# A change to a kernel

A Trainium2 kernel in raw Bass. Each change is traced through the code before it is run; then its result is given, and at the end why.

## The inputs

From the reference program:

~~~python
kernel_name = 'mk_flamingo_gated_d2_seqx_r8_786ae6'
~~~

The reference program's inputs, by name, type and shape:

~~~text
x: float32 [16, 56, 128]
ctx_1024: float32 [16, 1500, 128]
mask_BxS2_ff1: float32 [16, 1500]
mask_BxS2_if1: int32 [16, 1500]
g_xattn: float32 [2]
g_ffn: float32 [2]
L0_xattn_wq: float32 [128, 128]
L0_xattn_wk: float32 [128, 128]
L0_xattn_wv: float32 [128, 128]
L0_xattn_ln_gamma: float32 [128]
L0_xattn_ln_beta: float32 [128]
L0_xattn_dense_w: float32 [128, 128]
L0_xattn_dense_b: float32 [128]
L0_ffn_w_gate: float32 [512, 128]
L0_ffn_w_up: float32 [512, 128]
L0_ffn_w_down: float32 [128, 512]
L1_xattn_W_q: float32 [128, 128]
L1_xattn_b_q: float32 [128]
L1_xattn_W_k: float32 [128, 128]
L1_xattn_b_k: float32 [128]
L1_xattn_W_v: float32 [128, 128]
L1_xattn_b_v: float32 [128]
L1_xattn_W_o: float32 [128, 128]
L1_xattn_b_o: float32 [128]
L1_ffn_gate_w: float32 [8, 128]
L1_ffn_w1: float32 [512, 8, 128]
L1_ffn_b1: float32 [8, 512]
L1_ffn_w2: float32 [128, 8, 512]
L1_ffn_b2: float32 [8, 128]
~~~

## The kernel

This version passes the check below. Parts that the changes do not touch are left out, as marked.

~~~python
from contextlib import ExitStack
import concourse.bass as bass
from concourse import mybir
ALU = mybir.AluOpType
ACT = mybir.ActivationFunctionType
AX = mybir.AxisListType
F32 = mybir.dt.float32
BF16 = mybir.dt.bfloat16
I32 = mybir.dt.int32
B, S, D = 16, 56, 128
S2 = 1500
H, DK = 16, 8
T, TK = 12, 125
GT, NG = 4, 3
NT = B // 2
HALF = 64
ND = B * S // 128
COLS = NT * 128
INNER = 512
FC = INNER // 128
E = 8
# ... lines 22 to 26 left out
PAIRW = 2 * S
PW = 32
OTW = 64
# ... lines 30 to 32 left out
EPS_LN, EPS_IN = 1e-5, 1e-6
# ... lines 34 to 76 left out
    i, par = at
# ... lines 78 to 91 left out
    i, par = at
# ... lines 93 to 113 left out
    i, par = at
# ... lines 115 to 121 left out
def loads(b, par, n=1):
    return 8 * n * b + (16 - 8 * par) * n
# ... lines 124 to 135 left out
def build(nc, xh, ctxT, m0, m1, gates, rows, bq, bk, wkv0, wq0, dense0, wg0, wu0, wd0, wq1, wk1, wv1, wo1,
          gatew, w1, b1, w2, b2, bv, ident_in, hmask_in, hmask1_in, pmask_in,
          rank_in, out):
    with ExitStack() as ctx:
        def sb(name, shape, dt=F32):
            return ctx.enter_context(nc.sbuf_tensor(name, shape, dt))
        sems = {}
        def sem(name):
            if name not in sems:
                sems[name] = ctx.enter_context(nc.semaphore(name))
            return sems[name]
        x = sb("x", [128, NT, D])
        xn = sb("xn", [128, NT, D])
        t0 = sb("t0", [128, NT, D])
        att = sb("att", [128, NT, D])
        xT = sb("xT", [128, COLS])
        qT = sb("qT", [128, COLS])
        stats = sb("stats", [128, NT, 6])
        mv = sb("mv", [128, NT, 2])
        sd = sb("sd", [128, NT])
        rstd = sb("rstd", [128, NT])
        ident = sb("ident", [128, 128])
        identb = sb("identb", [128, 128], BF16)
        onesf = sb("onesf", [128, 128])
        hmask = sb("hmask", [128, H])
        hmask1 = sb("hmask1", [128, H])
# ... lines 162 to 165 left out
        eps_ln = sb("eps_ln", [128, 1])
        eps_in = sb("eps_in", [128, 1])
        gate_sb = sb("gate_sb", [128, 4])
        th = sb("th", [128, 4])
        row = sb("row", [128, 4, D])
        GAMMA, BETA, DENSE_B, B_O = range(4)
        gmask = sb("gmask", [128, D])
        bmask = sb("bmask", [128, D])
        wkv = sb("wkv", [128, 2, D])
        wkv_mean = sb("wkv_mean", [128, 2])
        wq0_sb = sb("wq0_sb", [128, D])
        dense_sb = sb("dense_sb", [128, D])
        bq_sb = sb("bq_sb", [128, 1])
        bk_sb = sb("bk_sb", [128, 1])
        wq1_sb = sb("wq1_sb", [128, D])
        wk1_sb = sb("wk1_sb", [128, D])
# ... lines 182 to 188 stand in the diff
        kscale = sb("kscale", [128, B * T])
        kbias = sb("kbias", [128, B * T])
        kept = sb("kept", [128, B])
        anykept = sb("anykept", [128, B])
        cT = [sb(f"cT{n}", [128, S2]) for n in range(2)]
        kvall = sb("kvall", [128, B, KVW])
        hbeta = sb("hbeta", [128, D])
        ks2 = sb("ks2", [128, 2])
        qk = xT
        ss = sb("ss", [128, 2, 2 * GT])
        sdk = sb("sdk", [128, 2, 2 * GT])
        rk = sb("rk", [128, 2, GT, 4])
        arena = sb("arena", [128, 8264])
        KN = arena[:, 0:3072].rearrange("p (s t d) -> p s t d", s=6, t=GT)
        VN = arena[:, 3072:6216].rearrange("p (s t d) -> p s t d", s=6, t=GT)
# ... lines 204 to 216 left out
        spare = sb("spare", [128, 1])
# ... lines 218 to 243 left out
        O = sb("O", [128, 2 * PAIRW])
        rden = sb("rden", [128, 4, 4])
        an = sb("an", [128, D])
        anT = sb("anT", [128, D])
        xe = sb("xe", [128, D])
        seen = sb("seen", [128, 1])
# ... lines 250 to 262 left out
        xd = t0[:, 0:ND, :]
        ps = ctx.enter_context(nc.psum_tensor("ps", [128, 8, 512], F32))
        ps2 = ps[:, :, :].rearrange("p b n -> p (b n)")
        def bank4(k):
            return ps2[:, 512 * k:512 * k + 1024].rearrange("p (t d) -> p t d", t=NT)
        def nd_place(t):
            return (2, KVW * t) if t < 2 else ((t - 2) // 3, KVW * ((t - 2) % 3))
        mixed = nc.dram_tensor("mixed", (B, H * S, DK), F32, kind="Internal").ap()
        x_flat = nc.dram_tensor("x_flat", (B * S, D), F32, kind="Internal").ap()
        pg_flat = nc.dram_tensor("pg_flat", (B * S, E), F32, kind="Internal").ap()
        block = ctx.enter_context(nc.Block())
        def bc(ap, n, shape):
            return ap.unsqueeze(n).broadcast_to(shape)
        def x_of(n):
# ... lines 277 to 288 stand in the diff
                if wait:
# ... lines 290 to 297 stand in the diff
            for dst, src in ((dense_sb[:], dense0), (wgu[:, 0, :], wg0), (wgu[:, 1, :], wu0), (wdn[:], wd0),
                             (mi[0:TK, :], m1), (hmask1[:], hmask1_in), (pmask[:], pmask_in),
                             (bv_sb[:], bv), (bq_sb[:], bq), (bk_sb[:], bk), (wq1_sb[:], wq1), (wk1_sb[:], wk1),
                             (wv1_sb[:], wv1), (wo1_sb[:], wo1), (rank[:], rank_in),
                             (gw_sb[:], gatew), (b2_sb[:], b2)):
                sp.dma_start(dst, src).then_inc(sem("late_in"), 16)
            for par in range(2):
                sp.wait_ge(sem("y_ready"), NG * (B - 1 + par))
                sp.dma_start(cT[par][:], ctxT[:, S2 * par:S2 * par + S2]).then_inc(sem(f"ctx1_in{par}"), 16)
            def mix_out(tiles, done):
                for i in tiles:
                    for par in range(2):
                        sp.dma_start(mixed[2 * i + par].rearrange("(h s) e -> s h e", h=H),
                                     att[HALF * par:HALF * par + S, i, :].rearrange("s (h e) -> s h e", h=H)
                                     ).then_inc(sem(done), 16)
            def mix_in(tiles, done):
                for par in range(2):
                    sp.dma_start(att[HALF * par:HALF * par + S, tiles, :],
                                 mixed.rearrange("(i two) (s j) e -> two s i (j e)", two=2, s=S)[par][:, tiles, :]
                                 ).then_inc(sem(done), 16)
# ... lines 318 to 325 left out
            def load_ctx1(at):
                w, par = 2 * at[0] + at[1], at[1]
                sp.wait_ge(sem("side_ready"), filled(prev(at), "V2"))
                sp.dma_start(cT[par][:], ctxT[:, bass.ds((w + 2) * S2, S2)]).then_inc(sem(f"ctx1_in{par}"), 16)
            def spread(rows, j):
                return rows[1 + j:128:STRIDE, :]
            def stack(b, par, first_pair):
                if first_pair:
                    sp.wait_ge(sem(f"ks{par}_ready"), 1 + par)
                else:
                    sp.wait_ge(sem("sc_ready"), T * (b - 1))
# ... lines 337 to 340 left out
                sp.wait_ge(sem("q_ready"), b + 1)
# ... lines 342 to 353 left out
            def experts(i):
                for par in range(2):
# ... lines 356 to 359 left out
                    sp.dma_start(w1_sb[par], w1[:, bass.ds(e * INNER, INNER)]).then_inc(sem(f"w1_in{par}"), 16)
                    sp.dma_start(b1_sb[par][:], b1[:, bass.ds(e * FC, FC)]).then_inc(sem(f"b1_in{par}"), 16)
                    if not first:
                        sp.wait_ge(sem("down_ready"), 2 * (e - 1))
                    sp.dma_start(w2_sb[par], w2[:, bass.ds(e * INNER, INNER)]).then_inc(sem(f"w2_in{par}"), 16)
            experts(0)
            for ready, count, src, flat, dst, name in (("e_var", NT, x, x_flat, xd, "xd"),
                                                       ("pg_ready", 1, pg, pg_flat, pgd[:], "pgd")):
                sp.wait_ge(sem(ready), count)
                for par in range(2):
                    sp.dma_start(flat.rearrange("(i two s) d -> two s i d", two=2, s=S)[par],
                                 src[HALF * par:HALF * par + S, :, :]).then_inc(sem(name + "_out"), 16)
                sp.wait_ge(sem(name + "_out"), 32)
                sp.dma_start(dst, flat.rearrange("(t p) d -> p t d", p=128)).then_inc(sem(name + "_in"), 16)
            with sp.Fori(1, E // 2) as i:
                experts(i)
            sp.wait_ge(sem("moe_done"), 2 * E)
            sp.dma_start(out.rearrange("b s d -> (b s) d").rearrange("(t p) d -> p t d", p=128),
                         xd).then_inc(sem("out_done"), 16)
            sp.wait_ge(sem("out_done"), 16)
# ... lines 380 to 413 stand in the diff
                    ins = nc.tensor.matmul(ps2[0:TK, 1024 * g + 256 * t:1024 * g + 256 * t + 256],
# ... lines 415 to 439 stand in the diff
                    bank, c = nd_place(t)
                    nc.tensor.matmul(ps[r:r + HALF, bank, c:c + KVW],
                                     qT[:, HALF * b:HALF * b + HALF], kvall[:, b, :], start=True, stop=True)
                    ins = nc.tensor.matmul(ps[r:r + HALF, bank, c:c + D],
                                           qk[:, HALF * b:HALF * b + HALF], hbeta[:], start=False, stop=True,
                                           skip_group_check=True)
                return ins
            def pair(i):
                first = isinstance(i, int) and i == 0
# ... lines 449 to 460 stand in the diff
            in_pairs(pe, pair, B // 2)
            def chain(at, unit, n, bank):
                def has_freed(earlier):
                    name, = names(n, earlier)
                    at0 = at if name in units(at) else prev(at)
                    if bank_of(at0, name) != bank:
# ... lines 467 to 469 left out
                psb = ps[:, bank, :].bitcast(BF16)
                if unit == "AT":
                    pe.wait_ge(sem("mix_in0" if n < 2 else "mix_in1"), 32)
                    return nc.tensor.transpose(ps[:, bank, 0:D], att[:, n, :], ident[:])
                if unit == "DE":
                    has_freed("AT")
                    return nc.tensor.matmul(ps[:, bank, 0:D], rowsT[:, z, :], dense_sb[:], start=True, stop=True)
                if unit == "XT":
                    pe.wait_ge(sem("xq_ready"), n + 1)
                    return nc.tensor.transpose(psb[:, 0:D], xqb[:, z, :], identb[:])
# ... lines 480 to 505 left out
            def fill(at, unit, b, par):
                bank = bank_of(at, unit)
# ... lines 508 to 510 left out
                if unit[0] == "K":
                    k = int(unit[1])
                    if k == 0:
                        if isinstance(b, int) and b == 0:
                            pe.wait_ge(sem("late_in"), LATE)
                        pe.wait_ge(sem(f"ctx1_in{par}"), loads(b, par))
# ... lines 517 to 544 left out
                elif unit == "OT":
                    pe.wait_ge(sem("o_ready"), b + 1)
                    wanted = ident[:].rearrange("p (q n) -> p q n", q=4)
                    for c in range(2):
                        for k in range(2):
                            lhs, at0 = O[:, PAIRW * c + S * k:PAIRW * c + S * k + S], OTW * (2 * c + k) + DK * (1 - k)
# ... lines 551 to 562 left out
            pe.wait_ge(sem("kv_read"), B)
# ... lines 564 to 588 left out
            def scores(at, t, k, first):
                b, par = 2 * at[0] + at[1], at[1]
                n = b * T + t
                if t == 0 and k == 0:
                    pe.wait_ge(sem(f"stacked{par}"), loads(b, par, 2 * STACK))
# ... lines 594 to 653 left out
            def up(e, par, first):
                pe.wait_ge(sem(f"w1_in{par}"), loads(e, par))
# ... lines 656 to 663 left out
            def down(e, par, first):
                pe.wait_ge(sem(f"w2_in{par}"), loads(e, par))
                pe.wait_ge(sem("h_ready"), 8 * e + 8)
                for k in range(2):
                    if not first:
                        pe.wait_ge(sem("moe_done"), 2 * e + k - 3)
                    for t in range(min(4, ND - 4 * k)):
                        for c in range(FC):
                            lhs = hT[:, par, c, 512 * k + 128 * t:512 * k + 128 * t + 128]
# ... lines 673 to 676 left out
            def second_biases():
                pe.wait_ge(sem("pgd_in"), 16)
                pe.wait_ge(sem("pg_ready"), 1)
                nc.tensor.transpose(ps[0:ND * E, 7, 0:128], pgd[:].rearrange("p t e -> p (t e)"),
                                    ident[:]).then_inc(sem("pgT_ps"), 1)
# ... lines 682 to 687 left out
            def pair2(i):
                fixed = isinstance(i, int)
                first, last = fixed and i == 0, fixed and i == E // 2 - 1
# ... lines 691 to 694 left out
                if not last:
                    up(2 * i + 2, 0, False)
                if first:
                    pe.wait_ge(sem("b2_done"), 1)
                down(2 * i + 1, 1, first)
# ... lines 700 to 720 stand in the diff
                if not (first_pair and k < 2):
                    act.wait_ge(sem("ss_ready"), n - 1)
                nc.scalar.activation(SQ[0:TK, k % 2, :], ps2[0:TK, 1024 * g:1024 * g + 1024], ACT.Square,
                                     scale=float(D) ** -0.5).then_inc(sem("sq_ready"), 1)
            def deviation(n, k):
                act.wait_ge(sem("ss_ready"), n + 1)
                nc.scalar.activation(sdk[0:TK, k % 2, :], ss[0:TK, k % 2, :], ACT.Sqrt,
                                     bias=eps_in[0:TK, :]).then_inc(sem("sdk_ready"), 1)
            def values(n, k):
                act.wait_ge(sem("kn_ready"), n + 1)
                act.wait_ge(sem("emc_ready"), n + 1)
                for t in range(GT):
                    c0 = 1024 * (k % NG) + 256 * t + D
                    ins = nc.scalar.activation(VN[0:TK, k, t, 0:D], ps2[0:TK, c0:c0 + D], ACT.Copy,
                                               scale=VN[0:TK, k, t, D + 2:D + 3])
                ins.then_inc(sem("vn_ready"), 1)
# ... lines 737 to 748 stand in the diff
                    for g in range(NG):
# ... lines 750 to 769 stand in the diff
                act.wait_ge(sem("side_ready"), filled(at, unit))
                if g == 0 and not (fixed(b) and b < 2):
                    act.wait_ge(sem("pv_done"), T * (b - 1))
                nc.scalar.copy(Vp[par][0:TK, GT * g:GT * g + GT, :, 1:1 + 2 * DK],
                               ps[0:TK, bank_of(at, unit), :].rearrange("p (t j d) -> p t j d", t=GT, j=NPAIR)
                               ).then_inc(sem("side_free"), 1)
            def key_part1(at, unit, b, par):
# ... lines 777 to 781 left out
                nc.scalar.activation(krest[:, cols], ps[:, bank_of(at, unit), 0:KCW],
                                     ACT.Identity, bias=bk_sb[:]).then_inc(sem("side_free"), 1)
                act.wait_ge(sem("side_free"), emptied(at, unit))
                nc.scalar.copy(KP[par][0][:, cols], krest[:, cols]).then_inc(sem("kp1_ready"), 1)
            def key_part2(b, par):
                act.wait_ge(sem("rest_ready"), KC * (b + 1))
                nc.scalar.copy(KP[par][1][:], krest).then_inc(sem("kp2_ready"), 1)
            def chain(at, unit, n):
                bank, free = bank_of(at, unit), sem(free_of(at, unit))
# ... lines 791 to 794 left out
                if unit in ("AT", "LT"):
                    nc.scalar.copy(rowsT[:, z, :], ps[:, bank, 0:D]).then_inc(free, 1)
                elif unit == "XT":
                    nc.scalar.copy(xqT[:, z, :], psb[:, 0:D]).then_inc(free, 1)
# ... lines 799 to 802 left out
                elif unit == "HT":
                    nc.scalar.copy(hqT[:, z, :, :].rearrange("p c n -> p (c n)"), psb[:, 0:INNER]).then_inc(free, 1)
                elif unit == "Q1":
                    if not (fixed(n) and n < 2):
                        act.wait_ge(sem("q_ready"), 2 * n)
                    nc.scalar.activation(QP[0][:, z, :], ps[:, bank, 0:D], ACT.Identity,
                                         bias=bq_sb[:]).then_inc(sem("qp0_ready"), 1)
# ... lines 810 to 831 left out
            def exponentials(b, par, t, first):
# ... lines 833 to 837 left out
                src = ps[0:TK, 2 * (t % 2):2 * (t % 2) + 2, 0:HQ2]
                nc.scalar.activation(P[t % 2][0:TK, :].rearrange("p (k n) -> p k n", k=2), src, ACT.Exp,
                                     scale=kscale[0:TK, bass.ds(n, 1)],
                                     bias=kbias[0:TK, bass.ds(n, 1)]).then_inc(sem("p_ready"), 1)
            def take_sums(at, b):
                act.wait_ge(sem("pv_done"), T * (b + 1))
                if "OT" in units(prev(at)):
                    act.wait_ge(sem("side_ready"), filled(prev(at), "OT"))
                nc.scalar.copy(O[:], ps[:, 7, 0:2 * PAIRW]).then_inc(sem("o_ready"), 1)
            def mixed_rows(at):
                act.wait_ge(sem("side_ready"), filled(at, "FT"))
                nc.scalar.copy(anT[:], ps[:, 6, 0:D]).then_inc(sem("side_free"), 1)
            def normed_rows(at, n):
                act.wait_ge(sem("side_ready"), filled(at, "ET"))
                nc.scalar.copy(seen[:], eps_ln[:])
                nc.scalar.copy(xT[:, bass.ds(n * D, D)], ps[:, 6, 0:D]).then_inc(sem("side_free"), 1)
# ... lines 854 to 885 left out
            def inner(e, par, first_pair):
                act.wait_ge(sem(f"b1_in{par}"), loads(e, par))
                for u in range(8):
# ... lines 889 to 892 left out
                    nc.scalar.activation(hT[:, par, c, 8 * S * k:8 * S * k + 8 * S], ps[:, u % 4, 0:8 * S],
                                         ACT.Gelu_apprx_tanh,
                                         bias=b1_sb[par][:, c:c + 1]).then_inc(sem("h_ready"), 1)
# ... lines 896 to 900 left out
        def _(pool):
# ... lines 902 to 911 left out
            def keys(b, par, g, first):
# ... lines 913 to 915 left out
                nc.gpsimd.tensor_tensor(VN[0:TK, k, :, D:D + 3], emcat[0:TK, bass.ds(b * T + GT * g, GT), :],
                                        rk[0:TK, k % 2, :, 1:4], ALU.mult).then_inc(sem("emc_ready"), 1)
                pool.wait_ge(sem("kn_ready"), n + 1)
# ... lines 919 to 922 left out
                nc.gpsimd.tensor_tensor(kn, kn, bc(row[0:TK, BETA, :], 1, [TK, GT, D]),
                                        ALU.add).then_inc(sem("kb0_ready"), 1)
# ... lines 925 to 929 left out
            def key_part3(b, par):
                pool.wait_ge(sem("kp2_ready"), b + 1)
                nc.gpsimd.tensor_tensor(KP[par][2][:], krest, KP[par][1][:], ALU.subtract).then_inc(sem("kp3_ready"), 1)
            def parts(n):
# ... lines 934 to 937 left out
                nc.gpsimd.tensor_tensor(QP[2][:, z, :], qrest[:, z, :], QP[1][:, z, :],
                                        ALU.subtract).then_inc(sem("qp_ready"), 1)
            def masked(par, n):
                z = slot(n)
                nc.gpsimd.tensor_tensor(Qb[par][:], bc(QP[0][:, z, HALF * par:HALF * par + S], 1, [128, H, S]),
                                        bc(hmask1[:], 2, [128, H, S]), ALU.mult).then_inc(sem("qb_ready"), 1)
            def queries(b, par, n, at):
                if at is not None:
                    pool.wait_ge(sem("aux_ready"), filled(at, MXS[-1]))
                    pool.wait_ge(sem(f"stacked{par}"), loads(b - 2, par, 2 * STACK))
# ... lines 948 to 955 left out
                ins.then_inc(sem("q_ready"), 1)
            def deviation(n, j):
                z = slot(n)
                pool.wait_ge(sem("c_var"), turn(n, j, 3))
                nc.gpsimd.tensor_tensor(sd[:, z:z + 1], mv[:, z, 1:2], (eps_ln if j else eps_in)[:], ALU.add).then_inc(sem("eps_added"), 1)
                pool.wait_ge(sem("eps_added"), turn(n, j, 3))
                nc.gpsimd.tensor_tensor(rstd[:, z:z + 1], sd[:, z:z + 1], mhalf[:], ALU.pow).then_inc(sem("rstd_ready"), 1)
            def biased(n):
                nc.gpsimd.tensor_tensor(x_of(n), x_of(n), bmask[:], ALU.add).then_inc(sem("bo_added"), 1)
            def last_deviation(n):
                pool.wait_ge(sem("e_var"), n + 1)
                nc.gpsimd.tensor_tensor(sd[:, 2:3], mv[:, 2, 1:2], eps_ln[:], ALU.add).then_inc(sem("e_added"), 1)
                pool.wait_ge(sem("e_added"), n + 1)
                nc.gpsimd.tensor_tensor(rstd[:, 2:3], sd[:, 2:3], mhalf[:], ALU.pow).then_inc(sem("e_rstd"), 1)
# ... lines 970 to 1012 left out
        def _(dve):
            v = nc.vector
            steps = [0]
            def step(ins):
# ... lines 1017 to 1072 stand in the diff
                                AX.X, ALU.add).then_inc(sem("ss_ready"), 1)
            def keys(b, n, k, first_pair):
                g = k % NG
                dve.wait_ge(sem("sdk_ready"), n + 1)
                if not (first_pair and k < 2):
                    dve.wait_ge(sem("emc_ready"), n - 1)
                r = rk[0:TK, k % 2, :, :]
                v.reciprocal(r[:, :, 0:4:3], sdk[0:TK, k % 2, :].rearrange("p (t j) -> p t j", j=2)
# ... lines 1081 to 1083 left out
                y = ps2[0:TK, 1024 * g:1024 * g + 1024].rearrange("p (t n) -> p t n", t=GT)[:, :, 0:D]
                v.tensor_tensor(KN[0:TK, k, :, :], y, bc(r[:, :, 0], 2, [TK, GT, D]),
                                ALU.mult).then_inc(sem("kn_ready"), 1)
            def relu(n, k):
                dve.wait_ge(sem("kb0_ready"), n + 1)
                kn = KN[0:TK, k, :, :]
                v.tensor_scalar(kn, kn, 0.0, EPS_IN, ALU.max, ALU.add).then_inc(sem("kp_ready"), 1)
            def state(b, par):
                dve.wait_ge(sem("kv_done"), NG * (b + 1) + SLOTS)
                dve.wait_ge(sem("ks2_ready"), b + 1)
                kv = ps[:, 6 + par, :]
                v.tensor_tensor(kvall[:, bass.ds(b, 1), 0:D], kv[:, 0:D].unsqueeze(1), gmask[:].unsqueeze(1), ALU.mult)
                v.tensor_tensor(kvall[:, bass.ds(b, 1), D:KVW], hmask[:].unsqueeze(1),
                                bc(kv[:, D + 1:D + 2], 1, [128, 1, H]), ALU.mult).then_inc(sem("kv_read"), 1)
            def pair(i):
                first = isinstance(i, int) and i == 0
                for par in range(2):
                    b = 2 * i + par
# ... lines 1102 to 1112 stand in the diff
            state(B - 2, 0)
            relu(last, SLOTS - 1)
            def nd(t):
                bank, c = nd_place(t)
                return ps[:, bank, c:c + KVW]
            def normalise(tiles):
                for t in tiles:
                    ins = v.tensor_scalar(xn[:, t, 0:H], nd(t)[:, D:KVW], EPS_IN, None, ALU.add)
                step(ins)
                lo, hi = tiles[0], tiles[-1] + 1
                step(v.reciprocal(xn[:, lo:hi, H:2 * H], xn[:, lo:hi, 0:H]))
                for t in tiles:
                    ins = v.tensor_tensor(att[:, t, :].rearrange("p (h d) -> p h d", h=H),
                                          nd(t)[:, 0:D].rearrange("p (h d) -> p h d", h=H),
                                          bc(xn[:, t, H:2 * H], 2, [128, H, DK]), ALU.mult)
# ... lines 1128 to 1131 left out
            def add_beta(lo, hi):
                step(v.tensor_tensor(x[:, lo:hi, :], x[:, lo:hi, :], bc(bmask[:], 1, [128, hi - lo, D]), ALU.add))
# ... lines 1134 to 1160 left out
            def masks():
                v.tensor_scalar(kscale[0:TK, :], keep[0:TK, :], SCALE, None, ALU.mult)
                step(v.tensor_scalar(keep[0:TK, :], keep[0:TK, :], 1.0, None, ALU.subtract))
                v.tensor_tensor(kbias[0:TK, :].rearrange("p (b t) -> p b t", b=B),
                                keep[0:TK, :].rearrange("p (b t) -> p b t", b=B),
                                bc(anykept[0:TK, :], 2, [TK, B, T]), ALU.mult).then_inc(sem("kb_ready"), 1)
# ... lines 1167 to 1175 left out
            def statistics(n, j, src):
                z = slot(n)
                v.bn_stats(stats[:, z, :], src).then_inc(sem("c_stat"), 1)
                dve.wait_ge(sem("c_stat"), turn(n, j, 3))
                pause()
                v.bn_aggr(mv[:, z, :], stats[:, z, :]).then_inc(sem("c_var"), 1)
            def key_rest(b, par, k):
                dve.wait_ge(sem("kp1_ready"), KC * b + (k + 1))
                cols = slice(KCW * k, KCW * k + KCW)
                v.tensor_tensor(krest[:, cols], krest[:, cols], KP[par][0][:, cols],
                                ALU.subtract).then_inc(sem("rest_ready"), 1)
# ... lines 1187 to 1192 left out
            def dense(at, n):
                z = slot(n)
                name, = names(n, "DE")
                src, free = opened(at, name)
                v.tensor_tensor(lin[:, z, :], src, row[:, DENSE_B, :], ALU.add).then_inc(free, 1)
                closed(at, name)
                statistics(n, 0, lin[:, z, :])
            def first_sum(n):
# ... lines 1201 to 1206 left out
                v.scalar_tensor_tensor(x_of(n), lin[:, z, :], rstd[:, z:z + 1], x_of(n), ALU.mult,
                                       ALU.add).then_inc(sem("x1_ready"), 1)
# ... lines 1209 to 1211 left out
            def row_steps(n, j, src):
# ... lines 1213 to 1219 left out
                v.reciprocal(qs[:, z:z + 1], cu[:, z:z + 1]).then_inc(sem("qs_ready"), 1)
# ... lines 1221 to 1238 left out
            def gate(at, n):
                z = slot(n)
                name, = names(n, "G")
                src, free = opened(at, name)
                dve.wait_ge(sem("tanh_ready"), n + 1)
                v.scalar_tensor_tensor(silu[:, z, :], silu[:, z, :], 1.0, src, ALU.add, ALU.mult).then_inc(free, 1)
            def hidden(at, n):
                z = slot(n)
                name, before_it = names(n, "U", "G")
                src, free = opened(at, name)
# ... lines 1249 to 1265 left out
            def second_sum(at, n):
                z = slot(n)
                name, = names(n, "DN")
                src, free = opened(at, name)
# ... lines 1270 to 1279 left out
            def query_parts(at, n):
                z = slot(n)
                name, = names(n, "Q1")
                src, free = opened(at, name)
# ... lines 1284 to 1315 left out
            def empty(at, unit, b, par):
                bank = bank_of(at, unit)
# ... lines 1318 to 1331 left out
            def heads(at, b, par):
                bank, r = bank_of(at, "OT"), slice(HALF * par, HALF * par + S)
# ... lines 1334 to 1340 left out
                dst = an[r, :].rearrange("p (c q k d) -> p k c q d", c=2, q=4, k=2)
                rd = rden[r, :, :].rearrange("p (c k) q -> p k c q", c=2)
                for k in range(2):
                    lo = (DK + 1) * (1 - k)
                    src = four[:, k::2, lo:lo + 4 * (DK + 1)].rearrange("p c (q n) -> p c q n", q=4)[:, :, :, 0:DK]
# ... lines 1346 to 1547 left out
~~~

## The check

Each version is built for the chip and then run in the instruction-level simulator with its race detector on. The run must end, and the outputs must be finite and agree with the reference within bounds. A version can fail by a data race, a semaphore race, a deadlock, NaN or inf, wrong values, a read of memory that it has not written, or a refusal by the build. The simulator fills memory that was never written with NaN and refuses most reads of bytes that still belong to an earlier tile.

## Change 1, to the kernel above

~~~diff
--- before.py
+++ after.py
@@ -182,7 +182,6 @@
         wv1_sb = sb("wv1_sb", [128, D])
         wo1_sb = sb("wo1_sb", [128, D])
         em = sb("em", [128, B * T])
-        em2 = sb("em2", [128, B * T])
         emcat = sb("emcat", [128, B * T, 3])
         mi = sb("mi", [128, B * T], I32)
         keep = sb("keep", [128, B * T])
@@ -277,12 +276,14 @@
             return x[:].rearrange("p t d -> p (t d)")[:, bass.ds(n * D, D)]
         @block.sync
         def _(sp):
+            sp.dma_start(wkv[:], wkv0).then_inc(sem("wkv_in"), 16)
+            sp.dma_start(cT[0][:, 0:GT * TK], ctxT[:, 0:GT * TK]).then_inc(sem("ctx0_first"), 16)
             sp.dma_start(x[:], xh).then_inc(sem("x_in"), 16)
             sp.dma_start(ident[:], ident_in).then_inc(sem("x_in"), 16)
-            sp.dma_start(wkv[:], wkv0).then_inc(sem("wkv_in"), 16)
+            sp.dma_start(em[0:TK, :], m0).then_inc(sem("em_in"), 16)
+            sp.dma_start(cT[0][:, GT * TK:S2], ctxT[:, GT * TK:S2]).then_inc(sem("ctx0_in0"), 16)
             sp.dma_start(row[:], rows).then_inc(sem("setup_in"), 16)
             sp.dma_start(wq0_sb[:], wq0).then_inc(sem("setup_in"), 16)
-            sp.dma_start(em[0:TK, :], m0).then_inc(sem("setup_in"), 16)
             sp.dma_start(hmask[:], hmask_in).then_inc(sem("setup_in"), 16)
             sp.dma_start(gate_sb[:], gates).then_inc(sem("setup_in"), 16)
             def load_ctx0(b, par, wait):
@@ -290,8 +291,10 @@
                     sp.wait_ge(sem("y_ready"), NG * (b - 1))
                 sp.dma_start(cT[par][:], ctxT[:, bass.ds(b * S2, S2)]).then_inc(sem(f"ctx0_in{par}"), 16)
             def pair0(i):
+                first = isinstance(i, int) and i == 0
                 for par in range(2):
-                    load_ctx0(2 * i + par, par, not (isinstance(i, int) and i == 0))
+                    if not (first and par == 0):
+                        load_ctx0(2 * i + par, par, not first)
             pair0(0)
             with sp.Fori(1, B // 2) as i:
                 pair0(i)
@@ -380,34 +383,35 @@
         LATE = 17 * 16
         @block.tensor
         def _(pe):
-            def transpose_tiles(src, bank, done):
-                for t in range(NT):
-                    ins = nc.tensor.transpose(bank4(bank)[:, t, :], src[:, t, :], ident[:])
-                    if t % 4 == 3:
-                        ins.then_inc(sem(done), 1)
-            def project_tiles(lhs, ready, w, bank, done):
-                for t in range(NT):
-                    if t % 4 == 0:
-                        pe.wait_ge(sem(ready), t // 4 + 1)
-                    ins = nc.tensor.matmul(bank4(bank)[:, t, :], lhs[:, 128 * t:128 * t + 128], w,
-                                           start=True, stop=True)
-                ins.then_inc(sem(done), 1)
-            pe.wait_ge(sem("x_in"), 32)
-            pe.wait_ge(sem("ln_done"), 1)
-            transpose_tiles(xn, 0, "xT0_ps")
-            pe.wait_ge(sem("setup_in"), 80)
-            project_tiles(xT, "xT0_ready", wq0_sb[:], 2, "q0_ps")
+            def turned_rows(half, bank):
+                pe.wait_ge(sem("x_in"), 32)
+                pe.wait_ge(sem("ln_done"), half + 1)
+                for t in range(4):
+                    ins = nc.tensor.transpose(ps[:, bank, D * t:D * t + D], xn[:, 4 * half + t, :], ident[:])
+                ins.then_inc(sem("xT0_ps"), 1)
+            def query_rows(half, bank):
+                pe.wait_ge(sem("setup_in"), 64)
+                pe.wait_ge(sem("xT0_ready"), half + 1)
+                if half:
+                    pe.wait_ge(sem("q0_in"), half)
+                for t in range(4 * half, 4 * half + 4):
+                    ins = nc.tensor.matmul(ps[:, bank, D * (t % 4):D * (t % 4) + D], xT[:, D * t:D * t + D],
+                                           wq0_sb[:], start=True, stop=True)
+                ins.then_inc(sem("q0_ps"), 1)
+            def turned_query(i, bank):
+                pe.wait_ge(sem("q_ready"), i + 1)
+                if bank == 6:
+                    pe.wait_ge(sem("kv_read"), 2 * i + 1)
+                nc.tensor.transpose(ps[:, bank, 0:D], xe[:], ident[:]).then_inc(sem("qT_ps"), 1)
             def y_group(b, par, g, first):
                 n = NG * b + g
-                if g == 0:
-                    pe.wait_ge(sem(f"ctx0_in{par}"), loads(b, par))
                 if first:
+                    pe.wait_ge(sem("wkv_ready" if g == 0 else "ctx0_in0"), 1 if g == 0 else 16)
                     if g == 0:
-                        pe.wait_ge(sem("wkv_ready"), 1)
-                    if g == 2:
-                        pe.wait_ge(sem("q0T_ready"), 2)
+                        pe.wait_ge(sem("ctx0_first"), 16)
                 else:
-                    pe.wait_ge(sem("kn_ready"), n - 2)
+                    if g == 0:
+                        pe.wait_ge(sem(f"ctx0_in{par}"), loads(b, par))
                     pe.wait_ge(sem("vn_ready"), n - 2)
                 for t in range(GT):
                     c0 = (GT * g + t) * TK
@@ -415,25 +419,28 @@
                                            cT[par][:, c0:c0 + TK], wkv[:].rearrange("p k d -> p (k d)"),
                                            start=True, stop=True)
                 ins.then_inc(sem("y_ready"), 1)
-            def kv_group(b, par, g, first):
+            def kv_group(b, par, g, first, last):
                 n = NG * b + g
-                if g == 0 and not first:
+                if g == 0 and first:
+                    pe.wait_ge(sem("q0_in" if par else "xT0_ready"), 2)
+                elif g == 0:
                     pe.wait_ge(sem("kv_read"), b - 1)
-                    pe.wait_ge(sem("ks2_ready"), b - 1)
+                    if par == 0:
+                        pe.wait_ge(sem("qT_ready"), b // 2)
                 pe.wait_ge(sem("kp_ready"), n + 1)
-                pe.wait_ge(sem("vn_ready"), n + 1)
-                pe.wait_ge(sem("emc_ready"), n + 1)
+                if last:
+                    pe.wait_ge(sem("vn_ready"), n + 1)
                 s6 = NG * par + g
                 for t in range(GT):
                     ins = nc.tensor.matmul(ps[:, 6 + par, 0:D + 2], KN[0:TK, s6, t, :], VN[0:TK, s6, t, 0:D + 2],
                                            start=(g == 0 and t == 0), stop=(g == NG - 1 and t == GT - 1))
                 ins.then_inc(sem("kv_done"), 1)
             pe.sem_inc(sem("kv_done"), SLOTS)
-            y_group(0, 0, 0, True)
-            pe.wait_ge(sem("q0_ready"), 1)
-            transpose_tiles(t0, 4, "q0T_ps")
-            for g in range(1, NG):
+            for g in range(NG):
                 y_group(0, 0, g, True)
+            turned_rows(0, 7)
+            turned_rows(1, 6)
+            query_rows(0, 7)
             def numerators(batches):
                 for b in batches:
                     t, r = b // 2, HALF * (b % 2)
@@ -449,12 +456,17 @@
                 last = isinstance(i, int) and i == B // 2 - 1
                 for g in range(NG):
                     y_group(2 * i + 1, 1, g, False)
-                    kv_group(2 * i, 0, g, first)
+                    kv_group(2 * i, 0, g, first, last)
+                    if first and g == 0:
+                        query_rows(1, 7)
                 for g in range(NG):
                     if not last:
                         y_group(2 * i + 2, 0, g, False)
-                    kv_group(2 * i + 1, 1, g, first)
+                        if g == 2:
+                            turned_query(i, 6)
+                    kv_group(2 * i + 1, 1, g, first, last)
                     if last and g == 1:
+                        turned_query(i, 3)
                         pe.wait_ge(sem("qk_ready"), 8)
                         numerators(range(0, 4)).then_inc(sem("nd_ready"), 1)
                         numerators(range(4, 8))
@@ -700,21 +712,27 @@
             in_pairs(pe, pair2, E // 2)
         @block.scalar
         def _(act):
-            def ln_std(n, eps):
-                act.wait_ge(sem("ln_var"), n)
-                nc.scalar.activation(sd[:], mv[:, :, 1], ACT.Sqrt, bias=eps[:]).then_inc(sem("ln_std"), 1)
-            def copy_halves(dst, bank, done, ready):
-                for k in range(2):
-                    act.wait_ge(sem(done), k + 1)
-                    nc.scalar.copy(dst[:, 512 * k:512 * k + 512], ps[:, bank + k, :]).then_inc(sem(ready), 1)
             def fill_ones(n, lo, hi):
                 nc.scalar.copy(KSF[n][:, lo:hi], two_ones[:].broadcast_to([128, hi - lo])).then_inc(sem(f"ks{n}_ready"), 1)
             act.wait_ge(sem("setup_done"), 1)
+            nc.scalar.activation(seen[:], eps_in[:], ACT.Sqrt, bias=eps_in[:])
             fill_ones(0, 0, KSW // 2 + 1)
-            ln_std(1, eps_ln)
-            copy_halves(xT, 0, "xT0_ps", "xT0_ready")
-            ln_std(2, eps_in)
-            copy_halves(qT, 4, "q0T_ps", "q0T_ready")
+            def row_deviations():
+                act.wait_ge(sem("ln_var"), 1)
+                nc.scalar.activation(sd[:], mv[:, :, 1], ACT.Sqrt, bias=eps_ln[:]).then_inc(sem("ln_std"), 1)
+            def turned_rows(half, bank):
+                act.wait_ge(sem("xT0_ps"), half + 1)
+                nc.scalar.copy(xT[:, 512 * half:512 * half + 512], ps[:, bank, :]).then_inc(sem("xT0_ready"), 1)
+            def query_rows(half, bank):
+                act.wait_ge(sem("q0_ps"), half + 1)
+                nc.scalar.copy(t0[:, 4 * half:4 * half + 4, :].rearrange("p t d -> p (t d)"),
+                               ps[:, bank, :]).then_inc(sem("q0_in"), 1)
+            def query_deviation(i):
+                act.wait_ge(sem("q_var"), i + 1)
+                nc.scalar.activation(sd[:, 0:1], mv[:, 0, 1:2], ACT.Sqrt, bias=eps_in[:]).then_inc(sem("q_std"), 1)
+            def turned_query(i, bank):
+                act.wait_ge(sem("qT_ps"), i + 1)
+                nc.scalar.copy(qT[:, bass.ds(D * i, D)], ps[:, bank, 0:D]).then_inc(sem("qT_ready"), 1)
             def square(b, par, g, first_pair):
                 n, k = NG * b + g, NG * par + g
                 act.wait_ge(sem("y_ready"), n + 1)
@@ -737,12 +755,12 @@
             def key_sums(b, par):
                 act.wait_ge(sem("kv_done"), NG * (b + 1) + SLOTS)
                 nc.scalar.copy(ks2[:, par:par + 1], ps[:, 6 + par, D:D + 1]).then_inc(sem("ks2_ready"), 1)
-            def beta_queries(b, par):
+            def beta_queries(b, par, tile):
                 act.wait_ge(sem("ks2_ready"), b + 1)
+                act.wait_ge(sem("qT_ready"), tile + 1)
                 cols = bass.ds(HALF * b, HALF)
                 nc.scalar.activation(qk[:, cols], qT[:, cols], ACT.Copy,
                                      scale=ks2[:, par:par + 1]).then_inc(sem("qk_ready"), 1)
-            act.wait_ge(sem("q0T_ready"), 2)
             def pair(i):
                 first = isinstance(i, int) and i == 0
                 for par in range(2):
@@ -750,20 +768,31 @@
                         k = NG * par + g
                         n = NG * (2 * i + par) + g
                         square(2 * i + par, par, g, first)
+                        if first and k == 0:
+                            row_deviations()
+                        if first and k in (3, 4):
+                            query_rows(k - 3, 7)
+                        if k == 2 and not first:
+                            turned_query(i - 1, 6)
                         if g == 0 and not first:
                             key_sums(2 * i + par - 2, par)
-                        if g == 1 and not first:
-                            beta_queries(2 * i + par - 2, par)
+                        if k >= 4 and not first:
+                            beta_queries(2 * i + k - 6, k - 4, i - 1)
                         if not (first and k < 1):
                             values(n - 1, (k - 1) % SLOTS)
+                        if first and k in (1, 2):
+                            turned_rows(k - 1, 8 - k)
                         deviation(n, k)
+                        if k == 3:
+                            query_deviation(i)
             in_pairs(act, pair, B // 2)
             key_sums(B - 2, 0)
             values(NG * B - 1, SLOTS - 1)
-            beta_queries(B - 2, 0)
+            turned_query(NT - 1, 3)
+            beta_queries(B - 2, 0, NT - 1)
             key_sums(B - 1, 1)
-            beta_queries(B - 1, 1)
-            act.wait_ge(sem("setup_in"), 80)
+            beta_queries(B - 1, 1, NT - 1)
+            act.wait_ge(sem("setup_in"), 64)
             nc.scalar.activation(th[:], gate_sb[:], ACT.Tanh).then_inc(sem("th_ready"), 1)
             def values1(at, unit, b, par):
                 g = int(unit[1])
@@ -1017,56 +1046,67 @@
                 steps[0] += 1
                 ins.then_inc(sem("dve_step"), 1)
                 dve.wait_ge(sem("dve_step"), steps[0])
-            def layernorm(n, src, dst, signal=None):
-                for t in range(NT):
-                    ins = v.bn_stats(stats[:, t, :], src[:, t, :])
-                step(ins)
-                for t in range(NT):
-                    ins = v.bn_aggr(mv[:, t, :], stats[:, t, :])
-                ins.then_inc(sem("ln_var"), 1)
-                dve.wait_ge(sem("ln_std"), n)
-                step(v.reciprocal(rstd[:], sd[:]))
-                for t in range(NT):
-                    ins = v.tensor_scalar(dst[:, t, :], src[:, t, :], mv[:, t, 0:1], rstd[:, t:t + 1],
-                                          ALU.subtract, ALU.mult)
-                if signal:
-                    ins.then_inc(sem(signal), 1)
-                else:
-                    step(ins)
-            def rows_of(k):
-                return bc(row[:, k, :], 1, [128, NT, D])
             v.memset(onesf[:], 1.0)
             v.memset(eps_ln[:], EPS_LN)
             v.memset(eps_in[:], EPS_IN)
             v.memset(mhalf[:], -0.5)
             v.memset(two_ones[:], TWO_ONES)
-            v.memset(an[:], 0.0)
-            v.memset(att[:], 0.0).then_inc(sem("setup_done"), 1)
-            dve.wait_ge(sem("x_in"), 32)
-            layernorm(1, x, xn, "ln_done")
-            step(v.tensor_copy(identb[:], ident[:]))
+            v.memset(an[:], 0.0).then_inc(sem("setup_done"), 1)
+            v.memset(att[:], 0.0)
+            v.memset(rk[:], 1.0)
             dve.wait_ge(sem("wkv_in"), 16)
             step(v.tensor_reduce(wkv_mean[:], wkv[:], AX.X, ALU.add, negate=True))
             step(v.tensor_scalar(wkv_mean[:], wkv_mean[:], 1.0 / D, None, ALU.mult))
             for k in range(2):
                 ins = v.tensor_scalar(wkv[:, k, :], wkv[:, k, :], wkv_mean[:, k:k + 1], None, ALU.add)
             ins.then_inc(sem("wkv_ready"), 1)
-            dve.wait_ge(sem("setup_in"), 80)
-            step(v.tensor_tensor(em2[0:TK, :], em[0:TK, :], em[0:TK, :], ALU.mult))
-            v.tensor_copy(emcat[0:TK, :, 0], em2[0:TK, :])
-            v.tensor_copy(emcat[0:TK, :, 2], em2[0:TK, :])
-            v.memset(rk[:], 1.0)
+            dve.wait_ge(sem("x_in"), 32)
+            for t in range(NT):
+                ins = v.bn_stats(stats[:, t, :], x[:, t, :])
+            step(ins)
+            for t in range(NT):
+                ins = v.bn_aggr(mv[:, t, :], stats[:, t, :])
+            ins.then_inc(sem("ln_var"), 1)
+            dve.wait_ge(sem("em_in"), 16)
+            two = bc(em[0:TK, :], 2, [TK, B * T, 2])
+            v.tensor_tensor(emcat[0:TK, :, 0:3:2], two, two, ALU.mult)
             v.tensor_copy(emcat[0:TK, :, 1], em[0:TK, :]).then_inc(sem("em_ready"), 1)
-            hm3 = bc(hmask[:], 2, [128, H, DK])
-            v.tensor_tensor(gmask[:].rearrange("p (h d) -> p h d", h=H),
-                            row[:, GAMMA, :].rearrange("p (h d) -> p h d", h=H), hm3, ALU.mult)
-            step(v.tensor_tensor(hbeta[:].rearrange("p (h d) -> p h d", h=H),
-                                 row[:, BETA, :].rearrange("p (h d) -> p h d", h=H), hm3, ALU.mult))
-            dve.wait_ge(sem("q0_ps"), 1)
-            layernorm(2, bank4(2), t0)
-            step(v.tensor_tensor(t0[:], t0[:], rows_of(GAMMA), ALU.mult))
-            step(v.tensor_tensor(t0[:], t0[:], rows_of(BETA), ALU.add))
-            v.tensor_scalar(t0[:], t0[:], 0.0, EPS_IN, ALU.max, ALU.add).then_inc(sem("q0_ready"), 1)
+            dve.wait_ge(sem("setup_in"), 64)
+            def normed_rows(half):
+                for t in range(4 * half, 4 * half + 4):
+                    ins = v.tensor_scalar(xn[:, t, :], x[:, t, :], mv[:, t, 0:1], rstd[:, t:t + 1],
+                                          ALU.subtract, ALU.mult)
+                ins.then_inc(sem("ln_done"), 1)
+            def head_masks():
+                step(v.tensor_copy(identb[:], ident[:]))
+                hm3 = bc(hmask[:], 2, [128, H, DK])
+                v.tensor_tensor(gmask[:].rearrange("p (h d) -> p h d", h=H),
+                                row[:, GAMMA, :].rearrange("p (h d) -> p h d", h=H), hm3, ALU.mult)
+                step(v.tensor_tensor(hbeta[:].rearrange("p (h d) -> p h d", h=H),
+                                     row[:, BETA, :].rearrange("p (h d) -> p h d", h=H), hm3, ALU.mult))
+            def query_of(i):
+                return t0[:].rearrange("p t d -> p (t d)")[:, bass.ds(i * D, D)]
+            def query_statistics(i, first):
+                dve.wait_ge(sem("q0_in"), 1 if first else 2)
+                v.bn_stats(stats[:, 0, :], query_of(i)).then_inc(sem("q_stat"), 1)
+            def query_variance(i):
+                dve.wait_ge(sem("q_stat"), i + 1)
+                v.bn_aggr(mv[:, 0, :], stats[:, 0, :]).then_inc(sem("q_var"), 1)
+            def centred_query(i):
+                dve.wait_ge(sem("q_std"), i + 1)
+                v.reciprocal(rstd[:, 0:1], sd[:, 0:1]).then_inc(sem("q_rstd"), 1)
+                v.scalar_tensor_tensor(query_of(i), query_of(i), mv[:, 0, 0:1], row[:, GAMMA, :], ALU.subtract,
+                                       ALU.mult).then_inc(sem("q_gamma"), 1)
+            def scaled_query(i):
+                dve.wait_ge(sem("q_rstd"), i + 1)
+                dve.wait_ge(sem("q_gamma"), i + 1)
+                v.scalar_tensor_tensor(query_of(i), query_of(i), rstd[:, 0:1], row[:, BETA, :], ALU.mult,
+                                       ALU.add).then_inc(sem("q_beta"), 1)
+            def clipped_query(i, first):
+                if not first:
+                    dve.wait_ge(sem("qT_ps"), i)
+                dve.wait_ge(sem("q_beta"), i + 1)
+                v.tensor_scalar(xe[:], query_of(i), 0.0, EPS_IN, ALU.max, ALU.add).then_inc(sem("q_ready"), 1)
             def norms(n, k):
                 dve.wait_ge(sem("sq_ready"), n + 1)
                 v.tensor_reduce(ss[0:TK, k % 2, :], SQ[0:TK, k % 2, :].rearrange("p (j d) -> p j d", d=D),
@@ -1102,11 +1142,29 @@
                     for g in range(NG):
                         n, k = NG * b + g, NG * par + g
                         norms(n, k)
+                        if first and k == 1:
+                            normed_rows(1)
                         if not (first and k < 2):
                             relu(n - 2, (k - 2) % SLOTS)
                         if g == 0 and not first:
                             state(b - 2, par)
+                        if k == 2:
+                            query_statistics(i, first)
+                        if k == 5:
+                            scaled_query(i)
                         keys(b, n, k, first)
+                        if first and k == 0:
+                            dve.wait_ge(sem("ln_std"), 1)
+                            step(v.reciprocal(rstd[:], sd[:]))
+                            normed_rows(0)
+                        if first and k == 3:
+                            head_masks()
+                        if k == 2:
+                            query_variance(i)
+                        if k == 4:
+                            centred_query(i)
+                        if k == 5:
+                            clipped_query(i, first)
             in_pairs(dve, pair, B // 2)
             last = NG * B - 1
             relu(last - 1, SLOTS - 2)
~~~

### Trace

1. Hunks in diff order.
   - `em2` goes.
   - SP: `wkv`, the first 500 columns of `cT[0]` (`ctx0_first`) and the rest (`ctx0_in0`) load early. `em` gets `em_in`, and `setup_in` falls to 64.
   - `pair0` skips the load of batch 0.
   - PE: `turned_rows`, `query_rows` and `turned_query` use banks 7, 6 and 3. Waits change in `y_group` and `kv_group`.
   - ACT: new `row_deviations`, `turned_rows`, `query_rows`, `query_deviation`, `turned_query`; `beta_queries` takes a tile.
   - DVE: the layernorms split into `normed_rows` and per-tile query steps with semaphores `q_stat`, `q_var`, `q_rstd`, `q_gamma`, `q_beta`, `q_ready`; `xe` is the staging row.

2. Loads. `setup_in` now counts row, wq0, hmask and gates: 4 × 16 = 64, which matches every new wait. For batch 0, group 0 waits `ctx0_first` 16 and groups 1 and 2 wait `ctx0_in0` 16. GT·TK = 500, so group 0 reads exactly the first piece. For b = 2, `loads(2, 0)` = 16 + 16 = 32: the second piece plus one later load. Counts agree. `em` is read only after `em_in` 16.

3. Removed waits: can `y_group` overwrite Y before `keys` reads it, now that `kn_ready` is gone? It still waits `vn_ready` n − 2, and `values` waits `kn_ready` n + 1 before it produces that increment. The key read is covered. In `kv_group`, `vn_ready` remains only for `last`. For b = 0, g = 0 (n = 0), the preceding `y_group(1, 1, 0)` has n = 3 and waits `vn_ready` 1, which is the dropped value n + 1. The same holds for par 1 through `y_group(2i + 2, ...)`. `emc_ready` is waited on by `values` before `vn_ready`. The removed `ks2_ready` is implied by `kv_read`, because `state` waits `ks2_ready` b + 1. These close.

4. Banks 6 and 7 in the first pair. `turned_rows(0, 7)` is read by ACT before `xT0_ready` 1, for which `query_rows(0, 7)` waits. The second `query_rows` waits `q0_in` 1. `kv_group` par 0 waits `xT0_ready` 2 before bank 6, and par 1 waits `q0_in` 2 before bank 7. No engine overlaps another there.

5. Does the first pair stall? ACT at k = 0 needs `ln_var`, signalled before DVE's loop. DVE then gets `sdk_ready` 1 and `ln_std` 1 and writes both halves by k = 1. ACT at k = 1 copies half 0, and at k = 2 half 1. DVE at k = 2 waits `q0_in` 1 inside `query_statistics`. ACT gives it at k = 3 after `square` for n = 3, which needs `y_ready` 4. PE's `y_group(1, 1, 0)` needs `vn_ready` 1, already given at ACT k = 1. ACT's `query_rows` stands before `values(2)`, so it does not need DVE's `keys(2)`. ACT then waits `q_var` 1 at the end of k = 3, which DVE gives after `keys(2)`. At k = 4 `q0_ps` 2 needs `kv_group(0, 0, 0)` first, that is `kp_ready` 1, given by `relu(0)` at DVE k = 2. No cycle.

6. Middle trip, i = 1. `turned_query(0, 6)` on PE waits `q_ready` 1 and `kv_read` 1, so the bank-6 sums of batch 0 have been read. `key_sums` read them before `ks2_ready`, before `kv_read`. ACT copies the query at k = 2 and signals `qT_ready` 1; `kv_group` for b = 2 waits `qT_ready` b // 2 = 1 before reusing bank 6. `xe` is rewritten only after `qT_ps` i.

7. Last trip, i = 7: bank 3 is used. It belongs to Y group 1. `kv_group` for n = 46 waits `vn_ready` 47 just before, so group 1's readers are done. `nd_place` names banks 0 to 2 only. Also `qk` aliases `xT`: `beta_queries` starts at k = 4 of pair 1, after ACT saw `q0_ps` 2, hence after PE finished reading `xT`.

8. DVE's small buffers. `bn_aggr` waits `q_stat`, and the two scaled steps wait `q_rstd`, `q_gamma` and `q_beta`. The Trainium skill's VectorE page says DRAIN does not make a same-engine read-after-write safe, and these waits supply the order. `mv[:, 0, :]` is rewritten at k = 2, after `normed_rows` for half 0 at k = 0. `sd[:, 0:1]` is rewritten by ACT only after `q_var`, which a later DVE instruction signals. These close.

9. New names: is each semaphore private? `sem(name)` returns one object per name: `if name not in sems`. `q_ready` is already in use. Pool's `queries` ends `ins.then_inc(sem("q_ready"), 1)`; SP's `stack` does `sp.wait_ge(sem("q_ready"), b + 1)`; ACT's `Q1` step does `act.wait_ge(sem("q_ready"), 2 * n)`. The change adds `clipped_query`: `.then_inc(sem("q_ready"), 1)`, run once per pair for i = 0..7.

10. Values. When the first phase ends, DVE alone has brought `q_ready` to 8. Pool's first increment, meant as 1, makes it 9. SP's wait for b = 0 is `>= 1`, for b = 7 `>= 8`: all are already met without any Pool work. For b = 8 the wait of 9 is met by Pool's batch 0. The later waits are all eight batches early. No hunk adjusts the constants, and no printed line clears the semaphore; `kv_done` gets a printed offset of SLOTS, `q_ready` gets none.

11. Could another wait in `stack` restore the order? The printed ones are `ks{par}_ready`, which is about the ones rows, and `sc_ready` T·(b − 1), which is about earlier scores. Lines 337 to 340 and 342 to 353 are left out. The printed `q_ready` wait is the one tied to Pool's `queries`. With it empty, SP's stacking DMAs may read query buffers while Pool is still to write them. ACT's `2 * n` at n = 2 is 4, also already met.

12. Is it rather a semaphore race? PE's phase-one waits meet only DVE's increments, in order. Pool's attention queries depend on the first phase through `att` and the chain, so DVE's eight increments precede Pool's. The wait is therefore met by the wrong increment rather than by unordered ones. What remains unordered is the memory traffic: Pool's write against the DMA read.

13. Weighing: the first phase holds on banks, counts and progress. The shared `q_ready` leaves the second phase's query buffers without their guard. A data race is the forecast. A read of unwritten bytes or a semaphore report is possible from the same fault, and ranks below it.

Verdict before the run: it fails with a data race (chance of passing: 5 in 100).

### Result

The version read memory that it had not written, or went out of bounds.

~~~text
RuntimeError: Attempt to read data for sbuf tensor QD0_0 (id: 86) accessed memory that's uninitialized
~~~

## Trying a fix

Steps 9 to 11 found this fault: `q_ready` already stands at 8 when the second phase starts. `QD0_0` is likely declared in left-out lines as a query buffer that the unguarded `stack` reads too early. The first phase's hand-off from DVE to PE needs its own semaphore.

~~~diff
--- before.py
+++ after.py
@@ -400,5 +400,5 @@
                 ins.then_inc(sem("q0_ps"), 1)
             def turned_query(i, bank):
-                pe.wait_ge(sem("q_ready"), i + 1)
+                pe.wait_ge(sem("q0_ready"), i + 1)
                 if bank == 6:
                     pe.wait_ge(sem("kv_read"), 2 * i + 1)
@@ -1107,5 +1107,5 @@
                     dve.wait_ge(sem("qT_ps"), i)
                 dve.wait_ge(sem("q_beta"), i + 1)
-                v.tensor_scalar(xe[:], query_of(i), 0.0, EPS_IN, ALU.max, ALU.add).then_inc(sem("q_ready"), 1)
+                v.tensor_scalar(xe[:], query_of(i), 0.0, EPS_IN, ALU.max, ALU.add).then_inc(sem("q0_ready"), 1)
             def norms(n, k):
                 dve.wait_ge(sem("sq_ready"), n + 1)
~~~

`q0_ready` lost its only printed uses in the change, so DVE can raise it to 8 and PE can wait on it from 1 to 8 without touching `q_ready`. That count then starts at 0 for Pool, and the waits in `stack` and the Q1 step mean what they did before. The total of semaphores grows by one. The remaining risk is that another new name also occurs in left-out lines, or that the early failure hid a later race. Chance of passing: 85 in 100.

The patched version passed the check.

The patched version, not run on a chip, confirms that the increments which the change added to `q_ready` caused the failure. The patch cures that, keeps the whole change and adds no wait. That `QD0_0` is a query buffer which `stack` reads stays a guess at left-out lines. "needs its own semaphore" is too strong: with the name shared, raising each later `q_ready` count by 8 would also restore the order.

## Why change 1 failed

The rule comes from the code: `sem(name)` keeps one object per name (`if name not in sems`), and a wait for at least a count cannot tell whose increments reached it. In the passing kernel the printed increment of this name is Pool's in `queries`, so the waits in SP's `stack` and ACT's `Q1` step meant what they counted.

A chip could be harmed too: its semaphores are counters, and a wait already satisfied holds nothing back, so stale bytes could be stacked. That outcome is not run.

The trace in hindsight. Steps 9 to 11 reach the real cause; the class went wrong in step 13, which forecasts a data race and says that a read of unwritten bytes "ranks below it". Step 10 already had the evidence: for batch 0 the value is 8 against a wait of 1, at the first use of the query buffers in the second phase. An access let through there can meet memory never written, which the check reports as such. Whether a race report would have come later is not run.

Step 10's "all eight batches early" does not make the later waits empty: from b = 8 onward Pool must still add increments, so those waits run eight counts ahead.

To carry over. When a change adds a semaphore to code that keys semaphores by name, search every use of that name and recompute each old wait with the new increments; a count left over before the first use means that the first wait can pass while its buffer is still unwritten.
